# A change to a kernel

A Trainium2 kernel in raw Bass for eight cores. Each change is traced through the code before it is run; then its result is given, and at the end why.

## The inputs

From the reference program:

~~~python
kernel_name = 'mk_seq_preln_d1_jaxref_1024_80472a'
def setup_inputs(seed: int = 0):
    np.random.seed(seed)
    _w = jnp.asarray
    def _L0_attn_setup():
        import jax, jax.numpy as jnp
        import numpy as np
        B, S, D, H, DH, FF = (4, 4096, 1024, 16, 64, 4096)
        EPS = 1e-06
        def _layer_norm(x, g, b):
            m = jnp.mean(x, axis=-1, keepdims=True)
            v = jnp.mean(jnp.square(x - m), axis=-1, keepdims=True)
            return (x - m) * jax.lax.rsqrt(v + 1e-05) * g + b
        key = jax.random.key(seed)
        ks = jax.random.split(key, 8)
        s = 0.02
        return {'src': jax.random.normal(ks[0], (B, S, D), dtype=jnp.float32), 'Wq': jax.random.normal(ks[1], (D, H * DH), dtype=jnp.float32) * s, 'bq': jnp.zeros((H * DH,), jnp.float32), 'Wk': jax.random.normal(ks[2], (D, H * DH), dtype=jnp.float32) * s, 'bk': jnp.zeros((H * DH,), jnp.float32), 'Wv': jax.random.normal(ks[3], (D, H * DH), dtype=jnp.float32) * s, 'bv': jnp.zeros((H * DH,), jnp.float32), 'Wo': jax.random.normal(ks[4], (H * DH, D), dtype=jnp.float32) * s, 'bo': jnp.zeros((D,), jnp.float32), 'W1': jax.random.normal(ks[5], (D, FF), dtype=jnp.float32) * s, 'b1': jnp.zeros((FF,), jnp.float32), 'W2': jax.random.normal(ks[6], (FF, D), dtype=jnp.float32) * s, 'b2': jnp.zeros((D,), jnp.float32), 'g1': jnp.ones((D,), jnp.float32), 'be1': jnp.zeros((D,), jnp.float32), 'g2': jnp.ones((D,), jnp.float32), 'be2': jnp.zeros((D,), jnp.float32)}
    _L0_attn_in = _L0_attn_setup()
    def _L0_ffn_setup():
        import jax, jax.numpy as jnp
        import numpy as np
        R = 64
        key = jax.random.key(seed)
        k1, k2, k3 = jax.random.split(key, 3)
        B, S, D_IN, D_OUT = (8, 4096, 1024, 1024)
        x = jax.random.normal(k1, (B, S, D_IN), dtype=jnp.float32)
        weight = jax.random.normal(k2, (D_OUT, D_IN), dtype=jnp.float32) * (1.0 / np.sqrt(D_IN))
        disha = jax.random.normal(k3, (R, D_OUT), dtype=jnp.float32) * 0.01
        return {'x': x, 'weight': weight, 'disha': disha}
    _L0_ffn_in = _L0_ffn_setup()
    _d = {
        "L0_attn_src": _L0_attn_in["src"],
        "L0_attn_Wq": _L0_attn_in["Wq"],
        "L0_attn_bq": _L0_attn_in["bq"],
        "L0_attn_Wk": _L0_attn_in["Wk"],
        "L0_attn_bk": _L0_attn_in["bk"],
        "L0_attn_Wv": _L0_attn_in["Wv"],
        "L0_attn_bv": _L0_attn_in["bv"],
        "L0_attn_Wo": _L0_attn_in["Wo"],
        "L0_attn_bo": _L0_attn_in["bo"],
        "L0_attn_W1": _L0_attn_in["W1"],
        "L0_attn_b1": _L0_attn_in["b1"],
        "L0_attn_W2": _L0_attn_in["W2"],
        "L0_attn_b2": _L0_attn_in["b2"],
        "L0_attn_g1": _L0_attn_in["g1"],
        "L0_attn_be1": _L0_attn_in["be1"],
        "L0_attn_g2": _L0_attn_in["g2"],
        "L0_attn_be2": _L0_attn_in["be2"],
        "L0_ffn_weight": _L0_ffn_in["weight"],
        "L0_ffn_disha": _L0_ffn_in["disha"],
    }
    _x0 = _d["L0_attn_src"]
    _d["L0_attn_src"] = jax.random.normal(jax.random.fold_in(jax.random.key(seed), 1), (8, 4096, 1024), dtype=_x0.dtype)
    del _x0
    return _d
~~~

## The kernel

This version passes the check below. Parts that the changes do not touch are left out, as marked.

~~~python
import contextlib
import numpy as np
import ml_dtypes
import concourse.bass as bass
import concourse.mybir as mybir
from concourse.bass_utils import run_bass_kernel_spmd
F32 = mybir.dt.float32
BF16 = mybir.dt.bfloat16
U8 = mybir.dt.uint8
AF = mybir.ActivationFunctionType
ALU = mybir.AluOpType
S, D, P, T, H, DH, FF = 4096, 1024, 128, 32, 16, 64, 4096
NCH = D // P
NFCH = FF // P
NSUP = T // 2
NG = T // 4
HALF = 512
EPS_LN = 1e-5
EPS_Z = 1e-6
BF = np.dtype(ml_dtypes.bfloat16)
def build_nc():
    nc = bass.Bass("TRN2", target_bir_lowering=False, dynamic_dma_scratch_size=2048)
    x_d = nc.dram_tensor("x", [S, D], F32, kind="ExternalInput").ap()
    wq_d = nc.dram_tensor("Wq", [D, D], F32, kind="ExternalInput").ap()
    wk_d = nc.dram_tensor("Wk", [D, D], F32, kind="ExternalInput").ap()
    wv_d = nc.dram_tensor("Wv", [D, D], F32, kind="ExternalInput").ap()
    wo_d = nc.dram_tensor("Wo", [D, D], F32, kind="ExternalInput").ap()
    w1_d = nc.dram_tensor("W1", [D, FF], F32, kind="ExternalInput").ap()
    w2_d = nc.dram_tensor("W2", [FF, D], F32, kind="ExternalInput").ap()
    wf_d = nc.dram_tensor("WfT", [D, D], F32, kind="ExternalInput").ap()
    dsh_d = nc.dram_tensor("disha2", [P, D], F32, kind="ExternalInput").ap()
    bqc_d = nc.dram_tensor("bqc", [P, NCH], F32, kind="ExternalInput").ap()
    bvc_d = nc.dram_tensor("bvc", [P, NCH], F32, kind="ExternalInput").ap()
    b1_d = nc.dram_tensor("b1c", [P, NFCH], F32, kind="ExternalInput").ap()
    bkb_d = nc.dram_tensor("bkr", [P, D], F32, kind="ExternalInput").ap()
    bob_d = nc.dram_tensor("bor", [P, D], F32, kind="ExternalInput").ap()
    b2b_d = nc.dram_tensor("b2r", [P, D], F32, kind="ExternalInput").ap()
    g1_d = nc.dram_tensor("g1r", [P, D], F32, kind="ExternalInput").ap()
    be1_d = nc.dram_tensor("be1r", [P, D], F32, kind="ExternalInput").ap()
    g2_d = nc.dram_tensor("g2r", [P, D], F32, kind="ExternalInput").ap()
    be2_d = nc.dram_tensor("be2r", [P, D], F32, kind="ExternalInput").ap()
    idb_d = nc.dram_tensor("identb", [P, P], BF16, kind="ExternalInput").ap()
    one_d = nc.dram_tensor("onesb", [P, P], BF16, kind="ExternalInput").ap()
    out_d = nc.dram_tensor("out", [S, D], F32, kind="ExternalOutput").ap()
    qt_d = nc.dram_tensor("qt_s", [NSUP, P, 2 * D], BF16, kind="Internal").ap()
    xb_d = nc.dram_tensor("xb_s", [T, P, D], F32, kind="Internal").ap()
    ARENA = 227072
    es = contextlib.ExitStack()
    with es:
        arena = es.enter_context(nc.sbuf_tensor("arena", [P, ARENA], U8))
        av = arena.ap()
        def VF(off, n):
            return av[:, off:off + 4 * n].bitcast(F32)
        def VB(off, n):
            return av[:, off:off + 2 * n].bitcast(BF16)
        def chunks(v):
            return v.rearrange("p (c s) -> p c s", c=NCH)
        w2_v = [VB(2048 * c, D) for c in range(NFCH)]
        REG = [65536 + 16384 * r for r in range(6)]
# ... lines 60 to 66 left out
        W = 163840
        srcT = [chunks(VB(REG[3], NCH * 512)), chunks(VB(REG[3] + 8192, NCH * 512)),
                chunks(VB(W + 53248, NCH * 512))]
        xbuf = [VF(W, D), VF(W + 4096, D)]
        zf = VF(W + 8192, D)
        kacc = VF(W + 12288, D)
        xbst = VF(W + 16384, D)
        be2b = VF(W + 20480, D)
        kbf = [VB(W + 24576, D), VB(W + 26624, D)]
        vbf = [VB(W + 28672, D), VB(W + 30720, D)]
        srcbf = [VB(W + 32768, D), VB(W + 34816, D)]
        kahi, kalo = srcbf
        qst = VB(W + 36864, 4 * D).rearrange("p (u c s) -> p u c s", u=4, c=NCH)
        bk1b = VF(W + 45056, D)
        eq = [VB(W + 49152, 512), VB(W + 50176, 512)]
        ebf = VB(W + 51200, D)
        slot = [VF(W + 4096 * k, D) for k in range(6)]
        g1b, be1b = VF(W + 24576, D), VF(W + 28672, D)
        bob = VB(W + 32768, D)
        nb = VB(W + 34816, D)
        g2b = VF(W + 36864, D)
        dsh2 = g2b
        x1T = [chunks(VB(W + 45056, NCH * 256)), chunks(VB(W + 40960, NCH * 256))]
        hT = [VB(W + 49152 + 512 * k, 256) for k in range(3)]
        qs = VB(W + 51200, 2 * D).rearrange("p (u c s) -> p u c s", u=2, c=NCH)
        qs1 = VB(W + 20480, 2 * D).rearrange("p (u c s) -> p u c s", u=2, c=NCH)
# ... lines 93 to 102 left out
        bqc, bq1c = VF(o + 1024, NCH), VF(o + 1056, NCH)
# ... lines 104 to 115 left out
        psY = es.enter_context(nc.psum_tensor("psY", [P, 2048], F32))
        psH = es.enter_context(nc.psum_tensor("psH", [P, 1024], F32))
        psS = es.enter_context(nc.psum_tensor("psS", [P, 1024], F32))
# ... lines 119 to 122 left out
        sbf = [psS.ap().bitcast(BF16)[:, 1024 * k:1024 * (k + 1)] for k in range(2)]
        psT = sbf[1]
        ps_ks = sbank[1][:, 0:NCH]
        def sema(name):
            return es.enter_context(nc.semaphore(name))
        s_id, s_const, s_rows = sema("id_in"), sema("const_in"), sema("rows_in")
        s_wk, s_wv, s_wq, s_wo = sema("wk_in"), sema("wv_in"), sema("wq_in"), sema("wo_in")
        s_w2, s_w1 = sema("w2_in"), [sema("w1_in%d" % j) for j in range(4)]
        s_x = [sema("x_in0"), sema("x_in1")]
        s_xbst = sema("xb_out")
        s_qst, s_q = sema("qt_out"), sema("qt_in")
        s_q1, s_g1, s_g2, s_bo, s_b2 = (sema("qt1_in"), sema("g1_in"), sema("g2_in"),
                                        sema("bo_in"), sema("b2_in"))
        s_xs, s_xb = [sema("xs_in0"), sema("xs_in1")], sema("xb_in")
        s_wf, s_dsh = [sema("wf_in0"), sema("wf_in1")], sema("dsh_in")
        s_out = [sema("out0"), sema("out1")]
        a_mem, a_bn, a_var, a_ln, a_rstd = (sema("a_mem"), sema("a_bn"), sema("a_var"),
                                            sema("a_ln"), sema("a_rstd"))
        a_src, a_tr, a_ev, a_k, a_v, a_z = (sema("a_src"), sema("a_tr"), sema("a_ev"),
                                            sema("a_k"), sema("a_v"), sema("a_z"))
        a_ke, a_kb, a_vb, a_kv, a_ks, a_xb = (sema("a_ke"), sema("a_kb"), sema("a_vb"),
                                              sema("a_kv"), sema("a_ks"), sema("a_xb"))
        a_q, a_qe, a_qm, a_qt = sema("a_q"), sema("a_qe"), sema("a_qm"), sema("a_qt")
        f_hi, f_lo, f_ks, f_kc, f_kv, f_kvz, f_ksz = (
            sema("f_hi"), sema("f_lo"), sema("f_ks"), sema("f_kc"), sema("f_kv"), sema("f_kvz"),
            sema("f_ksz"))
        f_nm, f_m, f_me, f_md, f_den, f_ln, f_z, f_q, f_mem = (
            sema("f_nm"), sema("f_m"), sema("f_me"), sema("f_md"), sema("f_den"), sema("f_ln"),
            sema("f_z"), sema("f_q"), sema("f_mem"))
        b_h, b_g, b_y, b_yd = sema("b_h"), sema("b_g"), sema("b_y"), sema("b_yd")
# ... lines 153 to 164 left out
        def home(j, sub):
            return slot[2 * (j % 3) + sub]
        def side(j):
            return slot[2 * ((j + 2) % 3) + 1]
        def ring(j, k):
            return slot[2 * (j % 3) + 1][:, HALF * (k % 2):HALF * (k % 2 + 1)]
        def qbuf(j):
            return qs1 if j == 1 else qs
        q_last = [sbank[0], ybank[2], sbank[0], ybank[3]]
        def q_bank(n):
            return sbank[0] if n < NCH * (NG - 2) else q_last[n % 4]
        def sync_a(sy):
# ... lines 177 to 191 left out
        def pool_a(gp):
            def x_be2(t):
                gp.wait_ge(s_x[t % 2], 16 * (t // 2 + 1))
                if t >= 1:
                    gp.wait_ge(s_xbst, 16 * t)
                else:
                    gp.wait_ge(s_rows, 64)
                gp.tensor_tensor(xbst[:, :], xbuf[t % 2][:, :], be2b[:, :], ALU.add).then_inc(a_xb, 1)
            def k_sum(t):
                gp.wait_ge(a_kb, t + 1)
                if t == 0:
                    gp.tensor_copy(kacc[:, :], kbf[0][:, :]).then_inc(a_ks, 1)
                else:
                    gp.wait_ge(a_ks, t)
                    gp.tensor_tensor(kacc[:, :], kacc[:, :], kbf[t % 2][:, :],
                                     ALU.add).then_inc(a_ks, 1)
            for w in range(NCH):
                gp.dma_start(wk_v[:, w, :], wk_d[w * P:(w + 1) * P, :]).then_inc(s_wk, 16)
# ... lines 210 to 213 left out
            x_be2(0)
            x_be2(1)
            for t in range(T):
                if t + 2 < T:
                    x_be2(t + 2)
                k_sum(t)
                gp.dma_start(w2_v[t][:, :], w2_d[t * P:(t + 1) * P, :]).then_inc(s_w2, 16)
                if t < NCH:
                    gp.dma_start(wo_v[:, t, :], wo_d[t * P:(t + 1) * P, :]).then_inc(s_wo, 16)
                elif t < 2 * NCH:
                    w = t - NCH
                    gp.dma_start(w1_v[0][:, w, :],
                                 w1_d[w * P:(w + 1) * P, 0:D]).then_inc(s_w1[0], 16)
        def q_exp(sc, n):
            c = n % NCH
            sc.wait_ge(a_q, n + 1)
            if n >= 2:
                sc.wait_ge(a_qt, n - 1)
            sc.activation(eq[n % 2][:, :], q_bank(n), AF.Exp, bias=bqc[:, c:c + 1]).then_inc(a_qe, 1)
        def q_store(eng, g):
            eng.wait_ge(a_qt, NCH * (g + 1))
            for u in range(2):
                eng.dma_start(qt_d[2 * g + u],
                              qst[:, 2 * u:2 * u + 2, :, :].rearrange("p u c s -> p (u c s)")
                              ).then_inc(s_qst, 16)
        def act_a(sc):
            def rstd(t):
                sc.wait_ge(a_var, t + 1)
                sc.activation(r0c[:, t:t + 1], r0c[:, t:t + 1], AF.Ln, bias=EPS_LN).then_inc(a_ln, 1)
                sc.wait_ge(a_ln, t + 1)
                sc.activation(r0c[:, t:t + 1], r0c[:, t:t + 1], AF.Exp,
                              scale=-0.5).then_inc(a_rstd, 1)
            def k_exp(t):
                sc.wait_ge(a_z, t + 1)
                if t >= 1:
                    sc.wait_ge(a_kb, t)
                sc.activation(ebf[:, :], zf[:, :], AF.Exp, bias=-1.0).then_inc(a_ke, 1)
            def v_out(t):
                sc.wait_ge(a_v, t + 1)
                if t >= 2:
                    sc.wait_ge(a_kv, t - 1)
                sc.activation(vbf[t % 2][:, :], psV, AF.Copy).then_inc(a_vb, 1)
            sc.wait_ge(a_mem, 3)
            for t in range(3):
                rstd(t)
            for t in range(T):
                if t + 3 < T:
                    rstd(t + 3)
                if t >= 8 and t % 4 == 0:
                    q_store(sc, t // 4 - 2)
                k_exp(t)
                if 4 <= t < T - 4:
                    q_exp(sc, 2 * (t - 4))
                v_out(t)
                if 4 <= t < T - 4:
                    q_exp(sc, 2 * (t - 4) + 1)
        def q_out(v, n):
            g, c = n // NCH, n % NCH
            v.wait_ge(a_qe, n + 1)
            v.tensor_scalar(eq[n % 2][:, :], eq[n % 2][:, :], 1.0, None, ALU.min).then_inc(a_qm, 1)
            v.wait_ge(a_qm, n + 1)
            if c == 0 and g >= 1:
                v.wait_ge(s_qst, 32 * g)
            v.scalar_tensor_tensor(qst[:, :, c, :], q_bank(n).rearrange("p (u s) -> p u s", u=4),
                                   bq1c[:, c:c + 1],
                                   eq[n % 2][:, :].rearrange("p (u s) -> p u s", u=4),
                                   ALU.add, ALU.max).then_inc(a_qt, 1)
        def dve_a(v):
            def stats(t):
                p = t % 2
                v.wait_ge(s_x[p], 16 * (t // 2 + 1))
                if t >= 2:
                    v.wait_ge(a_var, t - 1)
                v.bn_stats(bnst[p][:, 0, :], xbuf[p][:, 0:512])
                v.bn_stats(bnst[p][:, 1, :], xbuf[p][:, 512:1024]).then_inc(a_bn, 1)
                v.wait_ge(a_bn, t + 1)
                v.bn_aggr(mrc[:, :, t], bnst[p][:, :, :]).then_inc(a_var, 1)
            def norm(t):
                if t >= 2:
                    v.wait_ge(a_tr, t - 1)
                v.wait_ge(a_rstd, t + 1)
                v.tensor_scalar(srcbf[t % 2][:, :], xbuf[t % 2][:, :], m0c[:, t:t + 1],
                                r0c[:, t:t + 1], ALU.subtract, ALU.mult).then_inc(a_src, 1)
            def evac(t):
                g, lo = t // 4, (t % 4) * P
                v.wait_ge(a_tr, t + 1)
                if g >= 3:
                    v.wait_ge(a_q, NCH * (g - 2))
                v.tensor_copy(srcT[g % 3][:, :, lo:lo + P], chunks(psT)).then_inc(a_ev, 1)
            def k_in(t):
                v.wait_ge(a_k, t + 1)
                if t >= 1:
                    v.wait_ge(a_kb, t)
                else:
                    v.wait_ge(a_mem, 6)
                v.tensor_tensor(zf[:, :], psK, bk1b[:, :], ALU.add).then_inc(a_z, 1)
            def k_out(t):
                v.wait_ge(a_ke, t + 1)
                if t >= 2:
                    v.wait_ge(a_kv, t - 1)
                    v.wait_ge(a_ks, t - 1)
                v.scalar_tensor_tensor(kbf[t % 2][:, :], ebf[:, :], 1.0, zf[:, :], ALU.min,
                                       ALU.max).then_inc(a_kb, 1)
            v.memset(ec[:, 0:1], EPS_LN).then_inc(a_mem, 1)
            v.memset(km1[:, 0:1], -1.0).then_inc(a_mem, 1)
            v.memset(kez[:, 0:1], EPS_Z).then_inc(a_mem, 1)
            v.memset(mhc[:, 0:1], -0.5).then_inc(a_mem, 1)
            stats(0)
            stats(1)
            norm(0)
            norm(1)
            v.wait_ge(s_const, 32)
            v.tensor_scalar(bk1b[:, :], bk1b[:, :], 1.0, None, ALU.add).then_inc(a_mem, 1)
            v.tensor_scalar(bq1c[:, :], bqc[:, :], 1.0, None, ALU.add).then_inc(a_mem, 1)
            evac(0)
            stats(2)
            for t in range(T):
                if t + 1 < T:
                    evac(t + 1)
                if t + 2 < T:
                    norm(t + 2)
                if t + 3 < T:
                    stats(t + 3)
                k_in(t)
                k_out(t)
                if 4 <= t < T - 4:
                    q_out(v, 2 * (t - 4))
                    q_out(v, 2 * (t - 4) + 1)
        def q_proj(te, n):
            g, c = n // NCH, n % NCH
            if n < NCH * (NG - 2):
                if n >= 1:
                    te.wait_ge(a_qt, n)
            elif n % 2 == 0:
                te.wait_ge(a_qt, n - 1 if n > NCH * (NG - 2) else n)
            elif n < NCH * (NG - 2) + 4:
                te.wait_ge(a_vb, T)
            else:
                te.wait_ge(a_qt, n - 3)
            for w in range(NCH):
                ii = te.matmul(q_bank(n), wq_v[:, w, c * P:(c + 1) * P], srcT[g % 3][:, w, :],
                               start=(w == 0), stop=(w == NCH - 1))
            ii.then_inc(a_q, 1)
        def kv_sum(te, t):
            te.wait_ge(a_kb, t + 1)
            te.wait_ge(a_vb, t + 1)
            for c in range(NCH):
                ii = te.matmul(psH[:, c * P:(c + 1) * P], vbf[t % 2][:, c * P:(c + 1) * P],
                               kbf[t % 2][:, c * P:(c + 1) * P],
                               start=(t == 0 and c in (0, 4)), stop=(t == T - 1 and c in (3, 7)))
            ii.then_inc(a_kv, 1)
        def pe_a(te):
            def src_tr(t):
                te.wait_ge(a_src, t + 1)
                if t >= 1:
                    te.wait_ge(a_ev, t)
                else:
                    te.wait_ge(s_id, 16)
                for c in range(NCH):
                    ii = te.transpose(psT[:, c * P:(c + 1) * P],
                                      srcbf[t % 2][:, c * P:(c + 1) * P], identb[:, :])
                ii.then_inc(a_tr, 1)
            def proj(t, ps, wgt, done):
                lo = (t % 4) * P
                for w in range(NCH):
                    for nh in range(2):
                        ii = te.matmul(ps[:, nh * 512:(nh + 1) * 512],
                                       srcT[(t // 4) % 3][:, w, lo:lo + P],
                                       wgt[:, w, nh * 512:(nh + 1) * 512],
                                       start=(w == 0), stop=(w == NCH - 1))
                ii.then_inc(done, 1)
            src_tr(0)
            for t in range(T):
                if t + 1 < T:
                    src_tr(t + 1)
                te.wait_ge(a_ev, t + 1)
                if t == 0:
                    te.wait_ge(s_wk, 16 * NCH)
# ... lines 392 to 407 left out
        def x_in(sy, j, sub):
            sy.dma_start(home(j, sub)[:, :], x_d[(2 * j + sub) * P:(2 * j + sub + 1) * P, :]
                         ).then_inc(s_xs[sub], 16)
        def src_norm(sc, j, sub):
            t = 2 * j + sub
            sc.wait_ge(s_xs[sub], 16 * (j + 1))
            sc.activation(home(j, sub)[:, :], home(j, sub)[:, :], AF.Identity,
                          bias=nm0c[:, t:t + 1], scale=r0c[:, t:t + 1]).then_inc(b_src, 1)
        def bo_add(gp, j, sub):
            gp.wait_ge(b_src, 2 * j + sub + 1)
            gp.tensor_tensor(home(j, sub)[:, :], home(j, sub)[:, :], bob[:, :],
                             ALU.add).then_inc(b_bo, 1)
        def attn(te, j, sub, nh, bank):
            for c in range(NCH):
                ii = te.matmul(bank, qbuf(j)[:, sub, c, :],
                               m_v[:, c, nh * HALF:(nh + 1) * HALF], start=(c == 0),
                               stop=(c == NCH - 1))
            ii.then_inc(b_at, 1)
        def t_add(v, j, sub, nh, bank):
            half = home(j, sub)[:, nh * HALF:(nh + 1) * HALF]
            v.wait_ge(b_at, 4 * j + 2 * sub + nh + 1)
            v.wait_ge(b_bo, 2 * j + sub + 1)
            v.tensor_tensor(half, bank, half, ALU.add).then_inc(b_t, 1)
        def t_stats(v, j, sub):
            n = 2 * j + sub + 1
            v.wait_ge(b_t, 2 * n)
            v.bn_stats(bnst[sub][:, 0, :], home(j, sub)[:, 0:512])
            v.bn_stats(bnst[sub][:, 1, :], home(j, sub)[:, 512:1024]).then_inc(b_bnt, 1)
            v.wait_ge(b_bnt, n)
            v.bn_aggr(mvt[sub][:, :], bnst[sub][:, :, :]).then_inc(b_mvt, 1)
        def t_rstd(gp, j, sub):
            gp.wait_ge(b_mvt, 2 * j + sub + 1)
            gp.tensor_scalar(rt[sub][:, :], mvt[sub][:, 1:2], EPS_LN, None,
                             ALU.add).then_inc(b_et, 1)
            gp.wait_ge(b_et, 2 * j + sub + 1)
            gp.tensor_tensor(rt[sub][:, :], rt[sub][:, :], mhc[:, :], ALU.pow).then_inc(b_rt, 1)
        def x1(v, j, sub):
            n, hm = 2 * j + sub + 1, home(j, sub)
            v.wait_ge(b_mvt, n)
            v.scalar_tensor_tensor(hm[:, :], hm[:, :], mvt[sub][:, 0:1], g1b[:, :], ALU.subtract,
                                   ALU.mult).then_inc(b_gt, 1)
            v.wait_ge(b_gt, n)
            v.wait_ge(b_rt, n)
            v.scalar_tensor_tensor(hm[:, :], hm[:, :], rt[sub][:, 0:1], be1b[:, :], ALU.mult,
                                   ALU.add).then_inc(b_x1, 1)
        def x1_cast(sc, j, sub):
            sc.wait_ge(b_x1, 2 * j + sub + 1)
            if sub == 1:
                sc.wait_ge(b_tx, 2 * j + 1)
            elif j >= 2:
                sc.wait_ge(b_tn, 2 * (j - 1))
            elif j == 1:
                sc.wait_ge(b_tx, 2)
            sc.activation(nb[:, :], home(j, sub)[:, :], AF.Copy).then_inc(b_x1b, 1)
        def b2_add(gp, j, sub):
            gp.wait_ge(b_x1b, 2 * j + sub + 1)
            gp.tensor_tensor(home(j, sub)[:, :], home(j, sub)[:, :], b2b[:, :],
                             ALU.add).then_inc(b_b2, 1)
        def x1_tr(te, j, sub, bank):
            te.wait_ge(b_x1b, 2 * j + sub + 1)
            for c in range(NCH):
                ii = te.transpose(bank[:, c * P:(c + 1) * P], nb[:, c * P:(c + 1) * P],
                                  identb[:, :])
            ii.then_inc(b_tx, 1)
        def x1_out(sc, j, sub, bank):
            sc.wait_ge(b_tx, 2 * j + sub + 1)
            if j >= 2:
                sc.wait_ge(b_h, NFCH * (j - 1))
            elif j == 1:
                sc.wait_ge(s_qst, 32 * NG)
            sc.activation(x1T[j % 2][:, :, sub * P:(sub + 1) * P], chunks(bank),
                          AF.Copy).then_inc(b_xT, 1)
        def den(te, j, k, bank, done):
            for c in (2 * k, 2 * k + 1):
                lo = 256 * (c % 2)
                ii = te.matmul(bank[:, lo:lo + 256].rearrange("p (u s) -> p u s", u=2),
                               ksb[:, c, :], qbuf(j)[:, :, c, :], start=(c % 2 == 0),
                               stop=(c % 2 == 1))
            ii.then_inc(done, 1)
        def den_out(sc, j, k, bank):
            sc.wait_ge(b_den, 4 * (j - 2) + k + 1)
            if k >= 2:
                sc.wait_ge(b_qh, 4 * (j - 2) + k - 1)
            elif j >= 3:
                sc.wait_ge(s_out[1], 16 * (j - 2))
            sc.activation(ring(j, k), bank, AF.Identity, bias=EPS_Z).then_inc(b_de, 1)
        def q_hat(v, j, k, z, done):
            pair = qbuf(j)[:, :, 2 * k:2 * k + 2, :].rearrange("p u c s -> p c u s")
            v.tensor_tensor(pair, pair, z.rearrange("p (c u s) -> p c u s", c=2, u=2),
                            ALU.mult).then_inc(done, 1)
        def q_scale(v, j, k):
            n = 4 * (j - 2) + k + 1
            v.wait_ge(b_de, n)
            v.reciprocal(ring(j, k), ring(j, k)).then_inc(b_rc, 1)
            v.wait_ge(b_rc, n)
            q_hat(v, j, k, ring(j, k), b_qh)
        def xb_in(sy, j, sub):
            sy.dma_start(side(j)[:, :], xb_d[2 * j + sub]).then_inc(s_xb, 16)
        def u_add(v, j, k):
            half = home(j, k // 2)[:, (k % 2) * HALF:(k % 2 + 1) * HALF]
            v.wait_ge(b_yd, 4 * j + k + 1)
            v.wait_ge(b_b2, 2 * j + k // 2 + 1)
            v.tensor_tensor(half, ybank[k], half, ALU.add).then_inc(b_u, 1)
        def u_stats(v, j, sub):
            n = 2 * j + sub + 1
            v.wait_ge(b_u, 2 * n)
            v.bn_stats(bnst[2 + sub][:, 0, :], home(j, sub)[:, 0:512])
            v.bn_stats(bnst[2 + sub][:, 1, :], home(j, sub)[:, 512:1024]).then_inc(b_bnu, 1)
            v.wait_ge(b_bnu, n)
            v.bn_aggr(mvu[sub][:, :], bnst[2 + sub][:, :, :]).then_inc(b_mvu, 1)
        def u_rstd(gp, j, sub):
            gp.wait_ge(b_mvu, 2 * j + sub + 1)
            gp.tensor_scalar(ru[sub][:, :], mvu[sub][:, 1:2], EPS_LN, None,
                             ALU.add).then_inc(b_eu, 1)
            gp.wait_ge(b_eu, 2 * j + sub + 1)
            gp.tensor_tensor(ru[sub][:, :], ru[sub][:, :], mhc[:, :], ALU.pow).then_inc(b_ru, 1)
        def u_gain(v, j, sub):
            hm = home(j, sub)
            if j == 0 and sub == 0:
                v.wait_ge(s_g2, 16)
            v.wait_ge(b_mvu, 2 * j + sub + 1)
            v.scalar_tensor_tensor(hm[:, :], hm[:, :], mvu[sub][:, 0:1], g2b[:, :], ALU.subtract,
                                   ALU.mult).then_inc(b_gu, 1)
        def xa(v, j, sub):
# ... lines 532 to 535 left out
            v.scalar_tensor_tensor(hm[:, :], hm[:, :], ru[sub][:, 0:1], side(j)[:, :], ALU.mult,
                                   ALU.add).then_inc(b_xa, 1)
            v.wait_ge(b_xa, n)
            v.bn_stats(bnst[4 + sub][:, 0, :], hm[:, 0:512])
# ... lines 540 to 542 left out
        def x_rstd(gp, j, sub):
            gp.wait_ge(b_mvx, 2 * j + sub + 1)
            gp.tensor_scalar(rx[sub][:, :], mvx[sub][:, 1:2], EPS_LN, None,
                             ALU.add).then_inc(b_ex, 1)
            gp.wait_ge(b_ex, 2 * j + sub + 1)
            gp.tensor_tensor(rx[sub][:, :], rx[sub][:, :], mhc[:, :], ALU.pow).then_inc(b_rx, 1)
        def n_norm(v, j, sub):
            n = 2 * j + sub + 1
            v.wait_ge(b_rx, n)
            if sub == 0:
                v.wait_ge(b_tx, min(2 * j + 4, 2 * NSUP))
            else:
                v.wait_ge(b_tn, 2 * j + 1)
            v.tensor_scalar(nb[:, :], home(j, sub)[:, :], mvx[sub][:, 0:1], rx[sub][:, 0:1],
                            ALU.subtract, ALU.mult).then_inc(b_n, 1)
        def n_tr(te, j, sub, bank):
            te.wait_ge(b_n, 2 * j + sub + 1)
            for c in range(NCH):
                ii = te.transpose(bank[:, c * P:(c + 1) * P], nb[:, c * P:(c + 1) * P],
                                  identb[:, :])
            ii.then_inc(b_tn, 1)
        def n_out(sc, j, sub, bank):
            n = 2 * j + sub + 1
            sc.wait_ge(b_tn, n)
            if n >= 2:
                sc.wait_ge(b_wf, 2 * (n - 1))
            sc.activation(nT[:, :, :], chunks(bank), AF.Copy).then_inc(b_nT, 1)
        def final(te, j, sub, nh, bank):
            te.wait_ge(b_nT, 2 * j + sub + 1)
            for c in range(NCH):
                ii = te.matmul(bank, nT[:, c, :], wf_v[:, c, nh * HALF:(nh + 1) * HALF],
                               start=(c == 0), stop=(c == NCH - 1))
            ii.then_inc(b_wf, 1)
        def o_add(v, j, sub, nh, bank):
            half = home(j, sub)[:, nh * HALF:(nh + 1) * HALF]
            v.wait_ge(b_wf, 4 * j + 2 * sub + nh + 1)
            v.tensor_tensor(half, bank, half, ALU.add).then_inc(b_o, 1)
        def o_store(sy, j, sub):
            t = 2 * j + sub
            sy.wait_ge(b_o, 2 * t + 2)
            sy.dma_start(out_d[t * P:(t + 1) * P, :], home(j, sub)[:, :]).then_inc(s_out[sub], 16)
# ... lines 584 to 587 left out
        def sync_f(sy):
            sy.wait_ge(a_src, T)
            sy.wait_ge(a_xb, T)
            x_in(sy, 0, 0)
            x_in(sy, 0, 1)
            sy.wait_ge(a_kb, T)
            sy.wait_ge(a_q, Q0)
            sy.dma_start(qs[:, :, :, :].rearrange("p u c s -> p (u c s)"), qt_d[0]
                         ).then_inc(s_q, 16)
            sy.dma_start(qs1[:, :, :, :].rearrange("p u c s -> p (u c s)"), qt_d[1]
                         ).then_inc(s_q1, 16)
            sy.wait_ge(a_kv, T)
            sy.wait_ge(a_ks, T)
            sy.dma_start(g1b[:, :], g1_d).then_inc(s_g1, 16)
            sy.dma_start(be1b[:, :], be1_d).then_inc(s_g1, 16)
            sy.wait_ge(f_lo, 1)
            sy.wait_ge(f_kvz, 2)
            sy.wait_ge(b_src, 2)
            x_in(sy, 1, 0)
            x_in(sy, 1, 1)
            q_store(sy, NG - 2)
            q_store(sy, NG - 1)
            sy.wait_ge(s_xbst, 16 * T)
        def pool_f(gp):
            gp.wait_ge(a_mem, 6)
            gp.wait_ge(a_k, T)
            for w in range(NCH):
                gp.dma_start(w1_v[1][:, w, :],
                             w1_d[w * P:(w + 1) * P, D:2 * D]).then_inc(s_w1[1], 16)
            gp.wait_ge(a_q, Q0)
            gp.dma_start(b2b[:, :], b2b_d).then_inc(s_b2, 16)
            gp.wait_ge(f_ks, 1)
            gp.dma_start(bob[:, :], bob_d).then_inc(s_bo, 16)
            gp.wait_ge(s_bo, 16)
            bo_add(gp, 0, 0)
            bo_add(gp, 0, 1)
            gp.wait_ge(f_m, 16)
            for w in range(NCH):
                gp.dma_start(w1_v[2][:, w, :],
                             w1_d[w * P:(w + 1) * P, 2 * D:3 * D]).then_inc(s_w1[2], 16)
            t_rstd(gp, 0, 0)
            bo_add(gp, 1, 0)
            t_rstd(gp, 0, 1)
            bo_add(gp, 1, 1)
            gp.wait_ge(s_b2, 16)
            b2_add(gp, 0, 0)
            b2_add(gp, 0, 1)
            gp.wait_ge(a_q, NCH * NG)
            for w in range(NCH):
                gp.dma_start(w1_v[3][:, w, :],
                             w1_d[w * P:(w + 1) * P, 3 * D:4 * D]).then_inc(s_w1[3], 16)
        def act_f(sc):
            def m_out(j):
                c, nh = j // 2, j % 2
                sc.wait_ge(f_m, j + 1)
                sc.activation(m_v[:, c, nh * HALF:(nh + 1) * HALF], mbank[j % 4],
                              AF.Copy).then_inc(f_me, 1)
            def z_inv(j, k, bank):
                n = 4 * j + k + 1
                sc.wait_ge(f_den, n)
                if n >= 3:
                    sc.wait_ge(f_q, n - 2)
                sc.activation(zring[k % 2], bank, AF.Ln, bias=EPS_Z).then_inc(f_ln, 1)
                sc.wait_ge(f_ln, n)
                sc.activation(zring[k % 2], zring[k % 2], AF.Exp, scale=-1.0).then_inc(f_z, 1)
            q_exp(sc, Q0)
            q_exp(sc, Q0 + 1)
# ... lines 655 to 678 left out
        def dve_f(v):
            def m_out(j):
                c, nh = j // 2, j % 2
                v.wait_ge(f_m, j + 1)
                v.tensor_copy(m_v[:, c, nh * HALF:(nh + 1) * HALF], mbank[j % 4]).then_inc(f_md, 1)
            def z_mul(j, k):
                v.wait_ge(f_z, 4 * j + k + 1)
                q_hat(v, j, k, zring[k % 2], f_q)
            v.wait_ge(a_q, Q0)
            v.memset(kvz[:, :], 0.0).then_inc(f_mem, 1)
            v.memset(ksb[:, :, :], 0.0).then_inc(f_mem, 1)
# ... lines 690 to 692 left out
            v.wait_ge(a_ks, T)
            v.wait_ge(a_tr, T)
            v.tensor_copy(kahi[:, :], kacc[:, :]).then_inc(f_hi, 1)
            v.wait_ge(f_hi, 1)
# ... lines 697 to 704 left out
            for r in range(2):
# ... lines 706 to 712 left out
                v.tensor_tensor(kzp[a:b, :, a:b], kvp[a:b, :, a:b], ztmp[a:b, :, a:b],
                                ALU.add).then_inc(f_kvz, 1)
            for n in range(3, 6):
                q_out(v, Q0 + n)
# ... lines 717 to 733 left out
        def pe_f(te):
            def m_proj(j):
# ... lines 736 to 739 left out
                elif j >= 4:
                    te.wait_ge(f_me if j % 2 == 0 else f_md, (j - 4) // 2 + 1)
                te.matmul(mbank[j % 4], kvz[:, c * P:(c + 1) * P],
                          wo_v[:, c, nh * HALF:(nh + 1) * HALF], start=True,
# ... lines 744 to 749 left out
            te.wait_ge(a_z, T)
            te.wait_ge(a_ev, T)
            for nh in range(2):
                for part in (kahi, kalo):
# ... lines 754 to 764 left out
            for k in range(4):
                if k == 0:
                    te.wait_ge(s_q, 16)
                    te.wait_ge(f_kc, 1)
                    te.wait_ge(f_ksz, 2)
                else:
                    te.wait_ge(f_ln, k)
                den(te, 0, k, sbank[1], f_den)
                for j in range(4 * k, 4 * k + 4):
# ... lines 774 to 784 left out
            q_proj(te, Q0 + 12)
            te.wait_ge(s_q1, 16)
            te.wait_ge(b_t, 2)
            den(te, 1, 0, ybank[0], f_den)
            x1_tr(te, 0, 0, sbf[1])
            for k in range(1, 4):
                q_proj(te, Q0 + 12 + k)
                if k >= 2:
                    te.wait_ge(f_ln, 4 + k - 1)
                den(te, 1, k, ybank[k % 2], f_den)
            te.wait_ge(b_xT, 1)
            x1_tr(te, 0, 1, sbf[1])
        def sync_b(sy, i):
            if i == 0:
                sy.wait_ge(s_qst, 32 * NG)
                sy.dma_start(dsh2[:, :], dsh_d).then_inc(s_dsh, 16)
                sy.wait_ge(f_q, 8)
                for h in range(16):
                    c, lo = h // 2, HALF * (h % 2)
                    if h >= 2:
                        sy.wait_ge(b_ws, h - 1)
                    sy.dma_start(zring[h % 2], wf_d[c * P:(c + 1) * P, lo:lo + HALF]
                                 ).then_inc(s_wf[h % 2], 16)
                sy.wait_ge(b_ws, 16)
                sy.dma_start(g2b[:, :], g2_d).then_inc(s_g2, 16)
            else:
                sy.wait_ge(b_xa, 2 * i - 1)
                xb_in(sy, i - 1, 1)
                if i + 1 < NSUP:
                    sy.wait_ge(b_xa, 2 * i)
                    x_in(sy, i + 1, 1)
                o_store(sy, i - 1, 0)
                o_store(sy, i - 1, 1)
            if i + 2 < NSUP:
                if i >= 1:
                    sy.wait_ge(s_out[0], 16 * i)
                x_in(sy, i + 2, 0)
                sy.wait_ge(b_at, 4 * (i + 2) if i >= 1 else 4)
                sy.dma_start(qs[:, :, :, :].rearrange("p u c s -> p (u c s)"), qt_d[i + 2]
                             ).then_inc(s_q, 16)
                sy.wait_ge(b_qh, 4 * (i + 1))
            else:
                sy.wait_ge(s_out[1], 16 * i)
            xb_in(sy, i, 0)
        def pool_b(gp, i):
            def w_sum(h):
                c, lo = h // 2, HALF * (h % 2)
                gp.wait_ge(s_wf[h % 2], 16 * (h // 2 + 1))
                if h == 0:
                    gp.wait_ge(s_dsh, 16)
                gp.tensor_tensor(wf_v[:, c, lo:lo + HALF], zring[h % 2], dsh2[:, lo:lo + HALF],
                                 ALU.add).then_inc(b_ws, 1)
            if i == 0:
                t_rstd(gp, 1, 0)
# ... lines 839 to 861 left out
        def y_done(n):
            return n + 1 - (n + 1) // NFCH
        def act_b(sc, i):
            pre, post, far = i + 1 < NSUP, i >= 1, i + 2 < NSUP
            for c in range(NFCH):
                n = NFCH * i + c
                sc.wait_ge(b_h, n + 1)
                if n == 0:
                    sc.wait_ge(a_qt, NCH * NG)
                if n >= 3:
                    if c == 2:
# ... lines 873 to 875 left out
                sc.activation(hT[n % 3][:, :], hbank[n % 2], AF.Gelu,
                              bias=b1c[:, c:c + 1]).then_inc(b_g, 1)
                if c == 9 and post:
                    n_out(sc, i - 1, 0, sbf[0])
# ... lines 880 to 934 left out
                for k in range(4):
                    q_scale(v, i + 2, k)
        def y_step(te, n):
            i, c = n // NFCH, n % NFCH
            te.wait_ge(b_g, n + 1)
            if n == 0:
                te.wait_ge(s_w2, 16 * NFCH)
                te.wait_ge(f_ln, 8)
                te.wait_ge(a_qt, NCH * NG)
            for k in range(4):
                if c == 0 and i >= 1:
                    te.wait_ge(b_u, 4 * (i - 1) + k + 1)
                ii = te.matmul(ybank[k], hT[n % 3][:, (k // 2) * P:(k // 2 + 1) * P],
                               w2_v[c][:, (k % 2) * HALF:(k % 2 + 1) * HALF], start=(c == 0),
                               stop=(c == NFCH - 1))
                if c == NFCH - 1:
                    ii.then_inc(b_yd, 1)
            if c < NFCH - 1:
                ii.then_inc(b_y, 1)
        def pe_b(te, i):
            pre, post, far = i + 1 < NSUP, i >= 1, i + 2 < NSUP
            for c in range(NFCH):
# ... lines 957 to 969 left out
                if c == 0 and pre:
                    if i >= 1:
                        te.wait_ge(b_qh, 4 * i)
                        te.wait_ge(b_de, 4 * i)
                    else:
                        te.wait_ge(f_q, 8)
                        te.wait_ge(a_qt, NCH * NG)
                    attn(te, i + 1, 0, 0, sbank[0])
                if c == 1 and pre:
                    attn(te, i + 1, 0, 1, sbank[1])
                if c == 8 and post:
                    te.wait_ge(b_t, 4 * (i + 1) + 1 if pre else 4 * NSUP)
                    te.wait_ge(b_xT, 2 * i + 2)
                    n_tr(te, i - 1, 0, sbf[0])
# ... lines 984 to 1012 left out
                if c == 21 and far:
                    te.wait_ge(s_q, 16 * (i + 2))
                    te.wait_ge(b_t, 4 * (i + 1) + 4)
                    den(te, i + 2, 0, sbank[1], b_den)
# ... lines 1017 to 1030 left out
        LAST = NSUP - 1
        def sync_e(sy):
            sy.wait_ge(b_xa, 2 * LAST + 1)
            xb_in(sy, LAST, 1)
            o_store(sy, LAST, 0)
            o_store(sy, LAST, 1)
            sy.wait_ge(s_out[0], 16 * NSUP)
            sy.wait_ge(s_out[1], 16 * NSUP)
        def pool_e(gp):
            u_rstd(gp, LAST, 0)
            u_rstd(gp, LAST, 1)
            x_rstd(gp, LAST, 0)
            x_rstd(gp, LAST, 1)
        def act_e(sc):
            n_out(sc, LAST, 0, sbf[0])
            n_out(sc, LAST, 1, sbf[1])
# ... lines 1047 to 1075 left out
            def _(sy):
                sync_a(sy)
                sync_f(sy)
                for i in range(NSUP):
                    sync_b(sy, i)
                sync_e(sy)
            @blk.gpsimd
            def _(gp):
                pool_a(gp)
                pool_f(gp)
                for i in range(NSUP):
                    pool_b(gp, i)
                pool_e(gp)
            @blk.scalar
            def _(sc):
                act_a(sc)
                act_f(sc)
                for i in range(NSUP):
                    act_b(sc, i)
                act_e(sc)
            @blk.vector
            def _(v):
                dve_a(v)
                dve_f(v)
                for i in range(NSUP):
                    dve_b(v, i)
                dve_e(v)
            @blk.tensor
            def _(te):
                pe_a(te)
                pe_f(te)
                for i in range(NSUP):
                    pe_b(te, i)
                pe_e(te)
    return nc
def kernel(**inputs):
    x = np.asarray(inputs["L0_attn_src"], dtype=np.float32)
    B = x.shape[0]
    w = {k: np.asarray(v, dtype=np.float32) for k, v in inputs.items()}
    def rows(name):
        return np.ascontiguousarray(np.broadcast_to(w[name], (P, D)))
    def cols(name, n):
        return np.ascontiguousarray(w[name].reshape(n, P).T)
# ... lines 1119 to 1141 left out
~~~

## The check

Each version is built for the chip and then run in the instruction-level simulator with its race detector on. The run must end, and the outputs must be finite and agree with the reference within bounds. A version can fail by a data race, a semaphore race, a deadlock, NaN or inf, wrong values, a read of memory that it has not written, or a refusal by the build. The simulator fills memory that was never written with NaN and refuses most reads of bytes that still belong to an earlier tile.

## Change 1, to the kernel above

~~~diff
--- before.py
+++ after.py
@@ -42,7 +42,7 @@
     idb_d = nc.dram_tensor("identb", [P, P], BF16, kind="ExternalInput").ap()
     one_d = nc.dram_tensor("onesb", [P, P], BF16, kind="ExternalInput").ap()
     out_d = nc.dram_tensor("out", [S, D], F32, kind="ExternalOutput").ap()
-    qt_d = nc.dram_tensor("qt_s", [NSUP, P, 2 * D], BF16, kind="Internal").ap()
+    qt_d = nc.dram_tensor("qt_s", [NSUP, P, 2, NCH, P], BF16, kind="Internal").ap()
     xb_d = nc.dram_tensor("xb_s", [T, P, D], F32, kind="Internal").ap()
     ARENA = 227072
     es = contextlib.ExitStack()
@@ -76,7 +76,9 @@
         vbf = [VB(W + 28672, D), VB(W + 30720, D)]
         srcbf = [VB(W + 32768, D), VB(W + 34816, D)]
         kahi, kalo = srcbf
-        qst = VB(W + 36864, 4 * D).rearrange("p (u c s) -> p u c s", u=4, c=NCH)
+        qst = [VB(W + 36864 + 4096 * h, 2 * D).rearrange("p (u c s) -> p u c s", u=4, c=4)
+               for h in range(2)]
+        zq = [VB(2048 * 31, 512), VB(2048 * 31 + 1024, 512)]
         bk1b = VF(W + 45056, D)
         eq = [VB(W + 49152, 512), VB(W + 50176, 512)]
         ebf = VB(W + 51200, D)
@@ -130,7 +132,7 @@
         s_w2, s_w1 = sema("w2_in"), [sema("w1_in%d" % j) for j in range(4)]
         s_x = [sema("x_in0"), sema("x_in1")]
         s_xbst = sema("xb_out")
-        s_qst, s_q = sema("qt_out"), sema("qt_in")
+        s_qst, s_q = [sema("qt_out0"), sema("qt_out1")], sema("qt_in")
         s_q1, s_g1, s_g2, s_bo, s_b2 = (sema("qt1_in"), sema("g1_in"), sema("g2_in"),
                                         sema("bo_in"), sema("b2_in"))
         s_xs, s_xb = [sema("xs_in0"), sema("xs_in1")], sema("xb_in")
@@ -142,7 +144,7 @@
                                             sema("a_k"), sema("a_v"), sema("a_z"))
         a_ke, a_kb, a_vb, a_kv, a_ks, a_xb = (sema("a_ke"), sema("a_kb"), sema("a_vb"),
                                               sema("a_kv"), sema("a_ks"), sema("a_xb"))
-        a_q, a_qe, a_qm, a_qt = sema("a_q"), sema("a_qe"), sema("a_qm"), sema("a_qt")
+        a_q, a_qe, a_qt = sema("a_q"), sema("a_qe"), sema("a_qt")
         f_hi, f_lo, f_ks, f_kc, f_kv, f_kvz, f_ksz = (
             sema("f_hi"), sema("f_lo"), sema("f_ks"), sema("f_kc"), sema("f_kv"), sema("f_kvz"),
             sema("f_ksz"))
@@ -217,7 +219,8 @@
                 if t + 2 < T:
                     x_be2(t + 2)
                 k_sum(t)
-                gp.dma_start(w2_v[t][:, :], w2_d[t * P:(t + 1) * P, :]).then_inc(s_w2, 16)
+                if t < NFCH - 1:
+                    gp.dma_start(w2_v[t][:, :], w2_d[t * P:(t + 1) * P, :]).then_inc(s_w2, 16)
                 if t < NCH:
                     gp.dma_start(wo_v[:, t, :], wo_d[t * P:(t + 1) * P, :]).then_inc(s_wo, 16)
                 elif t < 2 * NCH:
@@ -229,13 +232,14 @@
             sc.wait_ge(a_q, n + 1)
             if n >= 2:
                 sc.wait_ge(a_qt, n - 1)
-            sc.activation(eq[n % 2][:, :], q_bank(n), AF.Exp, bias=bqc[:, c:c + 1]).then_inc(a_qe, 1)
-        def q_store(eng, g):
-            eng.wait_ge(a_qt, NCH * (g + 1))
+            sc.activation(eq[n % 2][:, :], q_bank(n), AF.Exp, bias=bqc[:, c:c + 1])
+            sc.activation(zq[n % 2][:, :], q_bank(n), AF.Identity,
+                          bias=bq1c[:, c:c + 1]).then_inc(a_qe, 1)
+        def q_store(eng, g, h):
+            eng.wait_ge(a_qt, NCH * g + 4 * (h + 1))
             for u in range(2):
-                eng.dma_start(qt_d[2 * g + u],
-                              qst[:, 2 * u:2 * u + 2, :, :].rearrange("p u c s -> p (u c s)")
-                              ).then_inc(s_qst, 16)
+                eng.dma_start(qt_d[2 * g + u][:, :, 4 * h:4 * h + 4, :],
+                              qst[h][:, 2 * u:2 * u + 2, :, :]).then_inc(s_qst[h], 16)
         def act_a(sc):
             def rstd(t):
                 sc.wait_ge(a_var, t + 1)
@@ -253,14 +257,27 @@
                 if t >= 2:
                     sc.wait_ge(a_kv, t - 1)
                 sc.activation(vbf[t % 2][:, :], psV, AF.Copy).then_inc(a_vb, 1)
+            def evac(t):
+                g, lo = t // 4, (t % 4) * P
+                sc.wait_ge(a_tr, t + 1)
+                if g >= 3:
+                    sc.wait_ge(a_q, NCH * (g - 2))
+                sc.activation(srcT[g % 3][:, :, lo:lo + P], chunks(psT), AF.Copy).then_inc(a_ev, 1)
             sc.wait_ge(a_mem, 3)
-            for t in range(3):
-                rstd(t)
+            rstd(0)
+            rstd(1)
+            evac(0)
             for t in range(T):
-                if t + 3 < T:
-                    rstd(t + 3)
-                if t >= 8 and t % 4 == 0:
-                    q_store(sc, t // 4 - 2)
+                if t + 1 < T:
+                    evac(t + 1)
+                if t + 2 < T:
+                    rstd(t + 2)
+                if 7 <= t < T - 4 and t % 4 == 3:
+                    q_store(sc, t // 4 - 1, 0)
+                if t >= 9 and t % 4 == 1:
+                    q_store(sc, t // 4 - 2, 1)
+                if t == 4:
+                    sc.wait_ge(a_mem, 6)
                 k_exp(t)
                 if 4 <= t < T - 4:
                     q_exp(sc, 2 * (t - 4))
@@ -270,14 +287,12 @@
         def q_out(v, n):
             g, c = n // NCH, n % NCH
             v.wait_ge(a_qe, n + 1)
-            v.tensor_scalar(eq[n % 2][:, :], eq[n % 2][:, :], 1.0, None, ALU.min).then_inc(a_qm, 1)
-            v.wait_ge(a_qm, n + 1)
-            if c == 0 and g >= 1:
-                v.wait_ge(s_qst, 32 * g)
-            v.scalar_tensor_tensor(qst[:, :, c, :], q_bank(n).rearrange("p (u s) -> p u s", u=4),
-                                   bq1c[:, c:c + 1],
-                                   eq[n % 2][:, :].rearrange("p (u s) -> p u s", u=4),
-                                   ALU.add, ALU.max).then_inc(a_qt, 1)
+            if c % 4 == 0 and g >= 1:
+                v.wait_ge(s_qst[c // 4], 32 * g)
+            v.scalar_tensor_tensor(qst[c // 4][:, :, c % 4, :],
+                                   eq[n % 2][:, :].rearrange("p (u s) -> p u s", u=4), 1.0,
+                                   zq[n % 2][:, :].rearrange("p (u s) -> p u s", u=4),
+                                   ALU.min, ALU.max).then_inc(a_qt, 1)
         def dve_a(v):
             def stats(t):
                 p = t % 2
@@ -294,12 +309,6 @@
                 v.wait_ge(a_rstd, t + 1)
                 v.tensor_scalar(srcbf[t % 2][:, :], xbuf[t % 2][:, :], m0c[:, t:t + 1],
                                 r0c[:, t:t + 1], ALU.subtract, ALU.mult).then_inc(a_src, 1)
-            def evac(t):
-                g, lo = t // 4, (t % 4) * P
-                v.wait_ge(a_tr, t + 1)
-                if g >= 3:
-                    v.wait_ge(a_q, NCH * (g - 2))
-                v.tensor_copy(srcT[g % 3][:, :, lo:lo + P], chunks(psT)).then_inc(a_ev, 1)
             def k_in(t):
                 v.wait_ge(a_k, t + 1)
                 if t >= 1:
@@ -325,31 +334,29 @@
             v.wait_ge(s_const, 32)
             v.tensor_scalar(bk1b[:, :], bk1b[:, :], 1.0, None, ALU.add).then_inc(a_mem, 1)
             v.tensor_scalar(bq1c[:, :], bqc[:, :], 1.0, None, ALU.add).then_inc(a_mem, 1)
-            evac(0)
             stats(2)
             for t in range(T):
-                if t + 1 < T:
-                    evac(t + 1)
                 if t + 2 < T:
                     norm(t + 2)
-                if t + 3 < T:
-                    stats(t + 3)
                 k_in(t)
                 k_out(t)
                 if 4 <= t < T - 4:
                     q_out(v, 2 * (t - 4))
+                if t + 3 < T:
+                    stats(t + 3)
+                if 4 <= t < T - 4:
                     q_out(v, 2 * (t - 4) + 1)
         def q_proj(te, n):
             g, c = n // NCH, n % NCH
             if n < NCH * (NG - 2):
                 if n >= 1:
-                    te.wait_ge(a_qt, n)
+                    te.wait_ge(a_qe, n)
             elif n % 2 == 0:
-                te.wait_ge(a_qt, n - 1 if n > NCH * (NG - 2) else n)
+                te.wait_ge(a_qe, n - 1 if n > NCH * (NG - 2) else n)
             elif n < NCH * (NG - 2) + 4:
                 te.wait_ge(a_vb, T)
             else:
-                te.wait_ge(a_qt, n - 3)
+                te.wait_ge(a_qe, n - 3)
             for w in range(NCH):
                 ii = te.matmul(q_bank(n), wq_v[:, w, c * P:(c + 1) * P], srcT[g % 3][:, w, :],
                                start=(w == 0), stop=(w == NCH - 1))
@@ -474,7 +481,8 @@
             if j >= 2:
                 sc.wait_ge(b_h, NFCH * (j - 1))
             elif j == 1:
-                sc.wait_ge(s_qst, 32 * NG)
+                sc.wait_ge(s_qst[0], 32 * NG)
+                sc.wait_ge(s_qst[1], 32 * NG)
             sc.activation(x1T[j % 2][:, :, sub * P:(sub + 1) * P], chunks(bank),
                           AF.Copy).then_inc(b_xT, 1)
         def den(te, j, k, bank, done):
@@ -592,21 +600,21 @@
             x_in(sy, 0, 1)
             sy.wait_ge(a_kb, T)
             sy.wait_ge(a_q, Q0)
-            sy.dma_start(qs[:, :, :, :].rearrange("p u c s -> p (u c s)"), qt_d[0]
-                         ).then_inc(s_q, 16)
-            sy.dma_start(qs1[:, :, :, :].rearrange("p u c s -> p (u c s)"), qt_d[1]
-                         ).then_inc(s_q1, 16)
+            sy.dma_start(qs[:, :, :, :], qt_d[0]).then_inc(s_q, 16)
+            sy.dma_start(qs1[:, :, :, :], qt_d[1]).then_inc(s_q1, 16)
             sy.wait_ge(a_kv, T)
             sy.wait_ge(a_ks, T)
             sy.dma_start(g1b[:, :], g1_d).then_inc(s_g1, 16)
             sy.dma_start(be1b[:, :], be1_d).then_inc(s_g1, 16)
             sy.wait_ge(f_lo, 1)
+            q_store(sy, NG - 2, 0)
             sy.wait_ge(f_kvz, 2)
             sy.wait_ge(b_src, 2)
             x_in(sy, 1, 0)
             x_in(sy, 1, 1)
-            q_store(sy, NG - 2)
-            q_store(sy, NG - 1)
+            q_store(sy, NG - 2, 1)
+            q_store(sy, NG - 1, 0)
+            q_store(sy, NG - 1, 1)
             sy.wait_ge(s_xbst, 16 * T)
         def pool_f(gp):
             gp.wait_ge(a_mem, 6)
@@ -633,6 +641,9 @@
             b2_add(gp, 0, 0)
             b2_add(gp, 0, 1)
             gp.wait_ge(a_q, NCH * NG)
+            gp.wait_ge(a_qt, NCH * NG)
+            gp.dma_start(w2_v[NFCH - 1][:, :],
+                         w2_d[(NFCH - 1) * P:NFCH * P, :]).then_inc(s_w2, 16)
             for w in range(NCH):
                 gp.dma_start(w1_v[3][:, w, :],
                              w1_d[w * P:(w + 1) * P, 3 * D:4 * D]).then_inc(s_w1[3], 16)
@@ -796,7 +807,8 @@
             x1_tr(te, 0, 1, sbf[1])
         def sync_b(sy, i):
             if i == 0:
-                sy.wait_ge(s_qst, 32 * NG)
+                sy.wait_ge(s_qst[0], 32 * NG)
+                sy.wait_ge(s_qst[1], 32 * NG)
                 sy.dma_start(dsh2[:, :], dsh_d).then_inc(s_dsh, 16)
                 sy.wait_ge(f_q, 8)
                 for h in range(16):
@@ -820,8 +832,7 @@
                     sy.wait_ge(s_out[0], 16 * i)
                 x_in(sy, i + 2, 0)
                 sy.wait_ge(b_at, 4 * (i + 2) if i >= 1 else 4)
-                sy.dma_start(qs[:, :, :, :].rearrange("p u c s -> p (u c s)"), qt_d[i + 2]
-                             ).then_inc(s_q, 16)
+                sy.dma_start(qs[:, :, :, :], qt_d[i + 2]).then_inc(s_q, 16)
                 sy.wait_ge(b_qh, 4 * (i + 1))
             else:
                 sy.wait_ge(s_out[1], 16 * i)
@@ -938,9 +949,11 @@
             i, c = n // NFCH, n % NFCH
             te.wait_ge(b_g, n + 1)
             if n == 0:
+                te.wait_ge(s_w2, 16 * (NFCH - 1))
+                te.wait_ge(f_ln, 8)
+                te.wait_ge(a_qe, NCH * NG)
+            if n == NFCH - 1:
                 te.wait_ge(s_w2, 16 * NFCH)
-                te.wait_ge(f_ln, 8)
-                te.wait_ge(a_qt, NCH * NG)
             for k in range(4):
                 if c == 0 and i >= 1:
                     te.wait_ge(b_u, 4 * (i - 1) + k + 1)
@@ -973,7 +986,7 @@
                         te.wait_ge(b_de, 4 * i)
                     else:
                         te.wait_ge(f_q, 8)
-                        te.wait_ge(a_qt, NCH * NG)
+                        te.wait_ge(a_qe, NCH * NG)
                     attn(te, i + 1, 0, 0, sbank[0])
                 if c == 1 and pre:
                     attn(te, i + 1, 0, 1, sbank[1])
~~~

### Trace

**Step 1. The diff, hunk by hunk.**
- `qt_d` becomes `[NSUP, P, 2, NCH, P]`, holding the same bytes.
- `qst` splits into two 4-chunk halves. `zq` is two 1024-byte tiles over `w2_v[31]`.
- `s_qst` becomes two semaphores, and `a_qm` goes.
- `pool_a` skips the load of `w2_v[31]`.
- `q_exp` adds an Identity activation into `zq`. `q_store` takes a half `h`.
- `act_a` gains `evac`, a new `rstd` order, half stores and `a_mem` 6.
- `q_out` becomes one op over `eq` and `zq`. DVE loses `evac`, and `stats` moves.
- `q_proj` waits on `a_qe` instead of `a_qt`.
- `x1_out`, `sync_f` and `sync_b` take the new semaphores and shapes.
- `pool_f` loads `w2_v[31]` late. `y_step` splits its `s_w2` wait. `y_step` and `pe_b` wait on `a_qe`.

**Step 2. Do the new views stay in place and keep matching shapes?**
`qst[0]` is W+36864..40960 and `qst[1]` is W+40960..45056, together the old 8192 bytes. `zq` is 63488..64512 and 64512..65536, exactly `w2_v[31]`, and REG[0] begins at 65536. A store moves `[P,2,4,128]` to `qt_d[..][:, :, 4h:4h+4, :]`, also `[P,2,4,128]`. Loads are `[P,2,8,128]` on both sides, with the partition in dim 0. Shapes agree.

**Step 3. Are the operands of q_exp and q_out legal and initialised?**
ScalarE reads PSUM and writes bf16 to SBUF. Both VectorE inputs are SBUF tiles starting at partition 0. `bq1c` is written by DVE as the sixth `a_mem` increment, and ACT runs `sc.wait_ge(a_mem, 6)` at t=4, ahead of `q_exp(0)`. The Exp has no increment, but the Identity after it on the same FIFO engine does, and q_out waits for `a_qe`. The arithmetic min(e,1) max (x+b+1) matches the old one. No fault here.

**Step 4. Can eq or zq be overwritten early?**
`q_exp(n)` waits for `a_qt >= n-1`, meaning q_out(n-2) is done. For n=2 that is 1, for n=30 it is 29, and for n=63 it is 62. Both parities are protected.

**Step 5. Does q_proj free banks correctly under a_qe?**
q_out no longer reads PSUM, so ACT is the last reader. n=1 waits for 1. n=48 waits for 48. n=50 waits for 49, so the read of 48 in `sbank[0]` is done. n=53 waits for 50, covering 49 in `ybank[2]`. n=49 and n=51 wait for `a_vb` T. `y_step(0)` and `attn(1,0,0)` wait for `a_qe` 64. The banks are free each time.

**Step 6. Does moving evac to ACT create a cycle?**
At start, norm(0) leads to src_tr(0), ACT evac(0), src_tr(1), evac(1), then rstd(2), whose stats(2) DVE issues before norm(2). In a middle trip t=10, ACT needs `a_tr` 12; src_tr(11) needs norm(11), issued in DVE trip 9. rstd(12) needs stats(12), also DVE trip 9, after q_out(10), whose q_exp(10) is in ACT trip 9. DVE norm(12) then needs `a_rstd` 13, given before k_exp(10). At the end, evac(31) comes in ACT trip 30. srcT reuse at t=12 needs `a_q` 8, and the q_proj calls 0..7 pair with trips 4..7. Parts of pe_a and sync_a are left out; the printed waits form no cycle.

**Step 7. Half stores: are any missed, or waited for before they are issued?**
ACT h=0 is at t=7,11,..,27 for g=0..5, and h=1 at t=9,13,..,29 for g=0..5. q_out(8) in trip 8 wants `s_qst[0]` 32, stored at t=7. q_out(12) in trip 10 wants `s_qst[1]` 32, stored at t=9. q_out(48) wants 192, stored at t=27. SP issues (6,0), (6,1), (7,0), (7,1). q_out(56) wants `s_qst[0]` 224 after (6,0), which needs only `a_qt` 52. q_out(60) wants `s_qst[1]` 224 after (6,1), which needs 56. Each half's next store follows a q_out that waited for the previous one, so these counts are exact. The position of q_exp(51) in act_f is left out.

**Step 8. Are the early reads of qt_d[0] and qt_d[1] still ordered after their stores?**
SP waits for `a_q` 48. q_proj(47) waits for `a_qe` 47, q_exp(46) for `a_qt` 45, and q_out(40) and q_out(44) waited for 160 on the two halves. That covers group 0.

**Step 9. Is the late w2_v[31] load safe against zq?**
Pool waits for `a_qt` 64 before the DMA, so the last `zq` read is finished. The consumer is c=31, and `if n == NFCH - 1` waits for 16·32 = 512 first. The bytes themselves are safe.

**Step 10. Is y_step's first wait met by the intended increments?**
`te.wait_ge(s_w2, 16 * (NFCH - 1))` asks for 496. Thirty-one DMAs from pool_a give 496 in all, but the thirty-second, in pool_f, adds 16 to the same `s_w2`. Pool gates it with `a_q` 64 and `a_qt` 64 only; no printed line in pool_a or pool_f waits for `s_w2` first. So the thirty-second can be in flight while one of the first thirty-one is unfinished.

Could PE's wait be ordered before that DMA? It would need Pool to wait for something PE produces after `y_step(0)`, but `a_qt` 64 does not depend on y_step. PE is also held by `f_q` 8 and `a_qe` 64 before `attn(1,0,0)`, which places its wait around or after Pool's issue. Neither order is established.

The total can therefore reach 496 from 30 full DMAs plus part of the thirty-first plus part of the thirty-second. The Trainium skill, on DMA: Bandwidth & Descriptors, says exactly this: up to 16 engines post +1 separately, and with two DMAs in flight on one semaphore a wait for an earlier one can pass on the later one's increments. Issuing both from Pool gives no completion order. The old code waited for 512, the sum of every increment, so it had no such ambiguity.

**Step 11. Remaining places.**
`x1T[1]` over `qst[1]` waits for both halves at 256. `dsh2` over `qst[0]` does too. `hT` over `eq` keeps the `a_qt` 64 wait at n=0. These close.

**Step 12. Weighing.**
The rearranged phase A holds on the printed lines. The one fault is the 496 wait on `s_w2`, unordered with the thirty-second DMA's increments. It is structural rather than a matter of timing, so a detector of semaphore races should report it. The data would probably have landed long before, making wrong values unlikely. The forecast is a semaphore race at `y_step(0)`.

Verdict before the run: it fails with a semaphore race (chance of passing: 13 in 100).

### Result

The version passed the check. It also gave the right result on a Trainium2 chip.

## Why change 1 passed

A near version deadlocked:

~~~text
DeadlockException: Deadlock detected!
simulate(): machine quiescent with 5 timeline(s) still parked — deadlock:
  Core 0: ACT waits for DVE, DVE waits for ACT.
  Core 0: ACT is stuck at I-1927 (EventSemaphore, just before kernel.py:241): a_qt (Sem150) is 48 and must be >= 52. DVE I-4736 (TensorScalarPtr, kernel.py:292) would add 1, but comes 16 instructions after I-4720, where DVE is stuck; 15 more instructions would add to it.
  Core 0: DVE is stuck at I-4720 (EventSemaphore, just before kernel.py:324): a_ke (Sem142) is 31 and must be >= 32. ACT I-1932 (Activation, kernel.py:254) would add 1, but comes 5 instructions after I-1927, where ACT is stuck.
[cut]
~~~

From that version to this one:

~~~diff
--- before.py
+++ after.py
@@ -273,5 +273,5 @@
                 if t + 2 < T:
                     rstd(t + 2)
-                if t >= 7 and t % 4 == 3:
+                if 7 <= t < T - 4 and t % 4 == 3:
                     q_store(sc, t // 4 - 1, 0)
                 if t >= 9 and t % 4 == 1:
~~~

The easiest place to break is the half store issued by ACT inside its own loop. `q_store(g, h)` waits for `a_qt >= NCH * g + 4 * (h + 1)`, and only DVE raises `a_qt`. In phase A, `q_out` runs for `4 <= t < T - 4`, so `a_qt` stops at 48.

`if 7 <= t < T - 4 and t % 4 == 3:` makes t=27 the last h=0 store: group 5, needing 44. The last h=1 store, at t=29, needs exactly 48. Groups 6 and 7 are stored by SP in `sync_f`, where a blocked wait does not hold ACT.

The near version lacked `t < T - 4`. At t=31 it issued `q_store(sc, 6, 0)`, needing 52, ahead of `k_exp(31)`. The message shows both ends: ACT parked with `a_qt` 48 against 52, and DVE parked with `a_ke` 31 against 32, the wait in `k_out(31)`. DVE's further `q_out` calls come after that wait. The deciding rule comes from the code and the message: an engine must not wait, ahead of its own increment, for work its partner issues after waiting on that increment.

The passing kernel before the change stored only up to group 5 from ACT, at t=28, needing 48.

The trace in hindsight. Step 10 went wrong. It said of the first 31 loads that "no printed line in pool_a or pool_f waits for `s_w2` first" and took them to be possibly unfinished when the last load starts. It assumed that only a wait on `s_w2` could order them. Pool passes `gp.wait_ge(s_bo, 16)` and `gp.wait_ge(s_b2, 16)` before issuing the load of `w2_v[NFCH - 1]`, and both loads were issued after the 31.

The Trainium skill, "DMA: Bandwidth & Descriptors", says that a SWDGE DMA has all 16 engines post their +1, each a strongly ordered write that lands after every earlier write of that engine. A full `s_bo` therefore puts all 496 increments before the last load. Whether the checker reasons this way is not shown.

Step 7 listed the store trips correctly, but did not test why t=31 must be excluded. Step 6 paired `q_proj` calls with trips that are not printed.

To carry over. Where a late SWDGE load shares a semaphore with earlier ones, check whether the issuing engine has already waited for the full count of another SWDGE load queued between them. Where stores with a wait are split inside a loop, compute each last-trip threshold against the partner's final count in that loop.
